# A change to a kernel

A Trainium2 kernel in raw Bass. Each change is traced through the code before it is run; then its result is given, and at the end why.

## The inputs

From the reference program:

~~~python
kernel_name = 'mk_flamingo_gated_d1_seqx_r8_4c9a9f'
~~~

The reference program's inputs, by name, type and shape:

~~~text
x: float32 [4, 256, 256]
ctx_2048: float32 [4, 256, 256]
g_xattn: float32 [1]
g_ffn: float32 [1]
L0_ffn_w_gate_up: float32 [1408, 256]
L0_ffn_w_down: float32 [256, 704]
~~~

## The kernel

This version passes the check below.

~~~python
from contextlib import ExitStack
import concourse.bass as bass
from concourse import mybir
ALU = mybir.AluOpType
ACT = mybir.ActivationFunctionType
AX = mybir.AxisListType
F32 = mybir.dt.float32
BF16 = mybir.dt.bfloat16
P = 128
POST = 7
X_LINKS = 6
START = 1
BANK = 512
RING = 3
UNITS = 6
ORDER = [("early", 0), ("early", 4), ("late", 0), ("early", 8), ("early", 12), ("late", 8)]
O_SLOT = [0, 2, 1, 3]
EARLY_UNITS = [(0,), (1,)]
LATE_UNITS = [(0, 1), (2, 3)]
def score_unit(m, late, u):
    return 3 * (m - 1) + 2 + u if late else 3 * m + u
def W_CHUNKS(w1T, w2T):
    chunks = []
    for first in (0, 4, 8):
        ts = range(first, min(first + 4, 11))
        for c in range(2):
            chunks.append(([lambda g, d, t=t, c=c: g[:, t, c * P:(c + 1) * P] for t in ts],
                           w1T[:, c, ts[0] * P:(ts[-1] + 1) * P], ts[-1] + 1))
    for first in (0, 2, 4):
        chunks.append(([lambda g, d, t=t, i=i: d[:, t, i * P:(i + 1) * P] for i in (first, first + 1) for t in range(2)],
                       w2T[:, first:first + 2, :].rearrange("p c n -> p (c n)"), 13))
    return chunks
def SCALE_CHUNKS(sw1_row, sw2_row):
    return [(range(0, 4), sw1_row[:, 0:4 * P]), (range(4, 8), sw1_row[:, 4 * P:8 * P]),
            (range(8, 11), sw1_row[:, 8 * P:11 * P]), (range(11, 13), sw2_row[:, :])]
ROUND = 1.5 * 2.0**23
QMAX = 127.0
QUANT_EPS = 1e-8
LN_EPS = 1e-5
MASKED = -1e30
def flamingo_gated_block(nc, x, ctx, g_xattn, g_ffn, w_gate_up, w_down, out):
    B, S, D = x.shape
    T = B * S // P
    QT = S // P
    HD = 16
    H = D // HD
    I = w_down.shape[1]
    OT = 2 * I // P
    DT = D // P
    IC = -(-I // P)
    SLOTS = P // HD
    SCALE = float(HD) ** -0.5
    assert QT == 2 and D == 256 and OT * P == 2 * I
    x_t = x.rearrange("b (t p) d -> p (b t) d", p=P)
    ctx_t = ctx.rearrange("b (t p) d -> p (b t) d", p=P)
    out_t = out.rearrange("b (t p) d -> p (b t) d", p=P)
    wgu_t = w_gate_up.rearrange("(t p) d -> p t d", p=P)
    wd_t = w_down.rearrange("(t p) i -> p t i", p=P)
    with ExitStack() as stack:
        def sb(name, shape, dt=F32):
            return stack.enter_context(nc.sbuf_tensor(name, shape, dt))
        def sem(name):
            return stack.enter_context(nc.semaphore(name))
        x_sb = sb("x_sb", [P, T, D])
        ctx_sb = sb("ctx_sb", [P, T, D])
        x1 = sb("x1", [P, T, D])
        wgu_sb = sb("wgu_sb", [P, OT, D])
        wd_sb = sb("wd_sb", [P, DT, IC * P])
        w1T = sb("w1T", [P, DT, OT * P], BF16)
        w2T = sb("w2T", [P, IC, D], BF16)
        sw1_row = sb("sw1_row", [P, OT * P])
        sw2_row = sb("sw2_row", [P, D])
        k_stack = sb("k_stack", [P, T, H, P], BF16)
        q_stack = sb("q_stack", [P, T, H, P], BF16)
        k_perm = x1
        k_parts = sb("k_parts", [P, 2, SLOTS, D], BF16)
        q_parts = sb("q_parts", [P, 2, SLOTS, D], BF16)
        k_rest = sb("k_rest", [P, 2, D])
        q_rest = sb("q_rest", [P, 2, D])
        q_ln = sb("q_ln", [P, 2, D])
        v_aug = sb("v_aug", [P, T, H, 32])
        probs = sb("probs", [P, RING, 1024])
        oT = sb("oT", [P, 4, S])
        att = sb("att", [P, QT, H, HD])
        cen = sb("cen", [P, T, D])
        xq = sb("xq", [P, T, D], BF16)
        xqT = sb("xqT", [P, T, DT, P], BF16)
        ident = sb("ident", [P, P])
        ident_b = sb("ident_b", [P, P], BF16)
        causal_all = sb("causal_all", [P, 4, P], BF16)
        causal_late = sb("causal_late", [P, 2, 2, P], BF16)
        bn1 = sb("bn1", [P, T, 6])
        mv1 = sb("mv1", [P, T, 2])
        bn2 = sb("bn2", [P, QT, 6])
        mv2 = sb("mv2", [P, QT, 2])
        rstd1 = sb("rstd1", [P, T])
        rstd2 = sb("rstd2", [P, T])
        neg_half = sb("neg_half", [P, T])
        neg_one = sb("neg_one", [P, T])
        neg_max = sb("neg_max", [P, T, H])
        nm_rest = sb("nm_rest", [P, T, H])
        nm_parts = sb("nm_parts", [P, 3, T, H], BF16)
        nmT = sb("nmT", [P, 3, P], BF16)
        gates = sb("gates", [P, 2])
        tg = sb("tg", [P, 2])
        rden = sb("rden", [P, QT, H])
        rdg = sb("rdg", [P, QT, H])
        wmax = sb("wmax", [P, OT + DT])
        wscale = sb("wscale", [P, OT + DT])
        winv = sb("winv", [P, OT + DT])
        cmax = sb("cmax", [P, T])
        amp = sb("amp", [P, T])
        sx = sb("sx", [P, T])
        rsx = sb("rsx", [P, T])
        qx = sb("qx", [P, T])
        sx_half = sb("sx_half", [P, T])
        sxx = sb("sxx", [P, T])
        h_unit = sb("h_unit", [P, T])
        h_unit_q = sb("h_unit_q", [P, T])
        hmax = sb("hmax", [P, 2])
        sh = sb("sh", [P, 2])
        shg = sb("shg", [P, 2])
        rsh = sb("rsh", [P, 2])
        qh = sb("qh", [P, 2])
        o_sb = sb("o_sb", [P, 2, D])
        hr = sb("hr", [P, 2, IC * P])
        q_room = q_stack[:, :, :, :].rearrange("p t h r -> p (t h r)")
        hqT = q_room[:, 0:2 * IC * P].rearrange("p (e n) -> p e n", e=2)
        y_sb = q_room[:, 2 * IC * P:2 * IC * P + 4 * D].bitcast(F32).rearrange("p (e n) -> p e n", e=2)
        k_room = k_stack[:, :, :, :].rearrange("p t h r -> p (t h r)").bitcast(F32)
        gu = k_room[:, 0:4 * I].rearrange("p (e n) -> p e n", e=2)
        th = k_room[:, 4 * I:6 * I].rearrange("p (e n) -> p e n", e=2)
        hv = k_room[:, 6 * I:8 * I].rearrange("p (e n) -> p e n", e=2)
        hw = k_room[:, 8 * I:10 * I].rearrange("p (e n) -> p e n", e=2)
        psum = stack.enter_context(nc.psum_tensor("psum", [P, 8 * BANK], F32))
        def banks(first, n, used=None):
            return psum[:, first * BANK:first * BANK + (used or n * BANK)]
        ps_scores = [banks(0, 2), banks(2, 2)]
        ps_q_turn = banks(4, 2).bitcast(BF16).rearrange("p (h r) -> p h r", h=H)
        ps_k_turn = banks(6, 2).bitcast(BF16).rearrange("p (h r) -> p h r", h=H)
        ps_nm = banks(6, 1)[:, 0:3 * P // 2].bitcast(BF16).rearrange("p (c r) -> p c r", c=3)
        ps_w = [banks(4, 1), banks(5, 1)]
        ps_sw = banks(7, 1)
        ps_o = [banks(4, 2), banks(6, 2)]
        ps_att = [o.rearrange("p (t h d) -> p t h d", t=QT, h=H) for o in ps_o]
        ps_x_turn = banks(4, 2, (T - QT) * D // 2).bitcast(BF16).rearrange("p (t c r) -> p t c r", c=DT, r=P)
        ps_x_late = banks(6, 1, QT * D // 2).bitcast(BF16).rearrange("p (t c r) -> p t c r", c=DT, r=P)
        ps_gu = [banks(0, 3, 2 * I), banks(3, 3, 2 * I)]
        ps_h_turn = banks(6, 2, IC * P)
        ps_y = psum[:, 8 * BANK - D:8 * BANK]
        s = {n: sem(n) for n in """x_in x_in_late ctx_in ctx_in_late gates_in wgu_in wd_in nm_rows o_out
            pool_own ident_made q_padded mask_made hr_padded tg_made
            stats1 mean1 rstd1_made q_ready q1_made qr_made q2_made q3_made q_turned q_stacked
            k_permuted k1_made kr_made k2_made k3_made k_copied k_turned k_stacked
            score_ready score_free nm_split nm_turned nmT_made
            w_max w_scaled w_inv w_round w_turned w_taken sw_spread sw_taken
            st_ready st_free probs_ready probs_free v_ready oT_made o_turned o_taken post mean2 cmax_made
            eps2 rstd2_made x_links x_scaled xq_made xq_turned xqT_made
            gu_ready gu_scaled tanh_done hv_made hw_made hmax_made h_scales qh_made hr_made h_turned hqT_made
            y_ready y_scaled o_made o_free""".split()}
        block = stack.enter_context(nc.Block())
        def tile(ap, n):
            return ap[:, bass.ds(n, 1)].squeeze(1) if not isinstance(n, int) else ap[:, n]
        def heads(ap):
            return ap.rearrange("p (h d) -> p h d", d=HD)
        @block.sync
        def _(sp):
            sp.dma_start(x_sb[:, 0:T // 2, :], x_t[:, 0:T // 2, :]).then_inc(s["x_in"], 16)
            sp.dma_start(x_sb[:, T // 2:T, :], x_t[:, T // 2:T, :]).then_inc(s["x_in_late"], 16)
            sp.dma_start(gates[:, 0:1], g_xattn.unsqueeze(0).to_broadcast([P, 1])).then_inc(s["gates_in"], 16)
            sp.dma_start(gates[:, 1:2], g_ffn.unsqueeze(0).to_broadcast([P, 1])).then_inc(s["gates_in"], 16)
            sp.dma_start(wgu_sb[:, :, :], wgu_t).then_inc(s["wgu_in"], 16)
            sp.dma_start(wd_sb[:, :, 0:I], wd_t).then_inc(s["wd_in"], 16)
            sp.wait_ge(s["nmT_made"], 1)
            sp.wait_ge(s["score_ready"], 3 * T)
            for part in range(3):
                row = 5 * HD + part
                sp.dma_start(q_stack[row:row + 1, :, :, :].rearrange("p t h r -> p (t h) r"),
                             nmT[:, part, :]).then_inc(s["nm_rows"], 16)
            with sp.Fori(0, T // 2) as i:
                for e in range(2):
                    n = 2 * i + e
                    sp.wait_ge(s["o_made"], n + 3)
                    sp.dma_start(tile(out_t, n), o_sb[:, e, :]).then_inc(s["o_out"], 16)
                    sp.wait_ge(s["o_out"], 16 * n + 16)
                    sp.sem_inc(s["o_free"], 1)
        @block.gpsimd
        def _(pool):
            own = [0]
            def const(ins):
                ins.then_inc(s["pool_own"], 1)
                own[0] += 1
                pool.wait_ge(s["pool_own"], own[0])
            pool.sem_inc(s["score_free"], 2)
            pool.sem_inc(s["st_free"], 2)
            pool.sem_inc(s["probs_free"], RING)
            pool.sem_inc(s["o_made"], 2)
            pool.sem_inc(s["o_free"], 2)
            for n in ("q_turned", "q3_made", "hr_made", "h_turned", "y_ready", "y_scaled", "oT_made", "o_taken",
                      "o_turned"):
                pool.sem_inc(s[n], START)
            const(pool.memset(neg_half[:, :], -0.5))
            const(pool.memset(neg_one[:, :], -1.0))
            const(pool.memset(k_parts[:, :, 5:8:2, :], 0.0))
            const(pool.memset(k_parts[:, :, 5, 0:3 * H], 1.0))
            pool.memset(q_parts[:, :, 5:8:2, :], 0.0).then_inc(s["q_padded"], 1)
            const(pool.memset(ident[:, :], 0.0))
            const(pool.affine_select(out=ident[:, :], in_=ident[:, :], compare_op=ALU.not_equal, fill=1.0, base=0,
                                     pattern=[[1, P]], channel_multiplier=-1))
            pool.tensor_scalar(ident_b[:, :], ident[:, :], 1.0, None, ALU.mult).then_inc(s["ident_made"], 1)
            def k_split(n, e):
                k, rest = k_perm[:, n], k_rest[:, e]
                if n >= 2:
                    pool.wait_ge(s["k_turned"], n - 1)
                pool.tensor_scalar(k_parts[:, e, 0], k, 1.0, None, ALU.mult).then_inc(s["k1_made"], 1)
                pool.wait_ge(s["k1_made"], n + 1)
                pool.tensor_tensor(rest, k, k_parts[:, e, 0], ALU.subtract).then_inc(s["kr_made"], 1)
                pool.wait_ge(s["kr_made"], n + 1)
                pool.tensor_scalar(k_parts[:, e, 1], rest, 1.0, None, ALU.mult).then_inc(s["k2_made"], 1)
                pool.wait_ge(s["k2_made"], n + 1)
                pool.tensor_tensor(k_parts[:, e, 2], rest, k_parts[:, e, 1], ALU.subtract).then_inc(s["k3_made"], 1)
                pool.wait_ge(s["k3_made"], n + 1)
            def v_copy(n):
                pool.tensor_scalar(v_aug[:, n, :, 0:HD], heads(ctx_sb[:, n]), 1.0, None,
                                   ALU.mult).then_inc(s["v_ready"], 1)
            def rstd(half):
                ts = slice(half * T // 2, (half + 1) * T // 2)
                pool.wait_ge(s["mean1"], (half + 1) * T // 2)
                const(pool.tensor_scalar(rstd1[:, ts], mv1[:, ts, 1], LN_EPS, None, ALU.add))
                pool.tensor_tensor(rstd1[:, ts], rstd1[:, ts], neg_half[:, ts], ALU.pow).then_inc(s["rstd1_made"], 1)
            rstd(0)
            pool.wait_ge(s["k_permuted"], 1)
            k_split(0, 0)
            rstd(1)
            k_split(1, 1)
            const(pool.memset(causal_all[:, :, :], 0.0))
            const(pool.affine_select(out=causal_all[:, :, :], in_=causal_all[:, :, :], compare_op=ALU.is_ge,
                                     fill=MASKED, base=0, pattern=[[0, 4], [-1, P]], channel_multiplier=1))
            const(pool.memset(causal_late[:, :, 0, :], 0.0))
            pool.tensor_scalar(causal_late[:, :, 1, :], causal_all[:, 0:2, :], 1.0, None,
                               ALU.mult).then_inc(s["mask_made"], 1)
            pool.wait_ge(s["k_permuted"], 2)
            k_split(2, 0)
            const(pool.memset(wd_sb[:, :, I:IC * P], ROUND))
            for n in range(3, T):
                k_split(n, n % 2)
                pool.wait_ge(s["w_inv"], 1)
                for t in range(3 * (n - 3), min(3 * (n - 2), OT + DT)):
                    w = wgu_sb[:, t, :] if t < OT else wd_sb[:, t - OT, 0:I]
                    pool.tensor_scalar(w, w, winv[:, t:t + 1], ROUND, ALU.mult, ALU.add).then_inc(s["w_round"], 1)
            assert 3 * (T - 3) >= OT + DT
            const(pool.memset(v_aug[:, :, :, HD:32], 0.0))
            const(pool.memset(v_aug[:, :, :, HD], 1.0))
            for n in range(T):
                v_copy(n)
            pool.memset(hr[:, :, I:IC * P], ROUND).then_inc(s["hr_padded"], 1)
            def rstd_x(b):
                two = slice(QT * b, QT * b + QT)
                pool.wait_ge(s["eps2"], b + 1)
                pool.tensor_tensor(rstd2[:, two], rstd2[:, two], neg_half[:, two], ALU.pow).then_inc(s["rstd2_made"], 1)
            for b in range(B):
                for u, (kind, _) in enumerate(ORDER):
                    pool.wait_ge(s["st_free"], UNITS * b + u + 3)
                    if kind == "early":
                        ap = probs[:, u % RING, :].rearrange("p (h q) -> p h q", h=4)[:, :, 0:P]
                        n_blocks = 4
                    else:
                        ap = probs[:, u % RING, :].rearrange("p (h q) -> p h q", h=8)
                        n_blocks = 8
                    pool.affine_select(out=ap, in_=ap, compare_op=ALU.is_ge, fill=0.0, base=0,
                                       pattern=[[0, n_blocks], [1, P]],
                                       channel_multiplier=-1).then_inc(s["probs_ready"], 1)
                if b > 0:
                    rstd_x(b - 1)
            rstd_x(B - 1)
            def times_up(n, e):
                pool.wait_ge(s["hv_made"], n + 1)
                if n >= 2:
                    pool.wait_ge(s["hr_made"], START + n - 1)
                pool.tensor_tensor(hw[:, e, :], hv[:, e, :], gu[:, e, I:2 * I], ALU.mult).then_inc(s["hw_made"], 1)
            def residual(n, e):
                pool.wait_ge(s["y_scaled"], START + n + 1)
                pool.wait_ge(s["o_free"], n + 1)
                pool.tensor_tensor(o_sb[:, e, :], y_sb[:, e, :], tile(x1, n), ALU.add).then_inc(s["o_made"], 1)
            for n in range(T + 2):
                if n >= 2:
                    residual(n - 2, n % 2)
                if n < T:
                    times_up(n, n % 2)
        @block.scalar
        def _(act):
            halves = [(slice(0, T // 2), "ctx_in"), (slice(T // 2, T), "ctx_in_late")]
            for ts, arrived in halves:
                act.dma_start(ctx_sb[:, ts, :], ctx_t[:, ts, :]).then_inc(s[arrived], 16)
            for ts, arrived in halves:
                act.wait_ge(s[arrived], 16)
                act.copy(k_perm[:, ts, :].rearrange("p t (d h) -> p t d h", h=H),
                         ctx_sb[:, ts, :].rearrange("p t (h d) -> p t d h", d=HD)).then_inc(s["k_permuted"], 1)
            act.wait_ge(s["gates_in"], 32)
            act.activation(tg[:, :], gates[:, :], ACT.Tanh).then_inc(s["tg_made"], 1)
            act.wait_ge(s["q_padded"], 1)
            def q1(n, e):
                act.wait_ge(s["q_ready"], n + 1)
                if not isinstance(n, int) or n >= 2:
                    act.wait_ge(s["q_turned"], START + n - 1)
                act.copy(q_parts[:, e, 0:3], q_ln[:, e].unsqueeze(1).to_broadcast([P, 3, D])).then_inc(s["q1_made"], 1)
            def q2(n, e):
                act.wait_ge(s["qr_made"], n + 1)
                act.copy(q_parts[:, e, 3:5], q_rest[:, e].unsqueeze(1).to_broadcast([P, 2, D])).then_inc(s["q2_made"], 1)
            def stack_q(n):
                act.wait_ge(s["q_turned"], START + n + 1)
                act.copy(tile(q_stack, n), ps_q_turn).then_inc(s["q_stacked"], 1)
            def stack_k(n):
                act.wait_ge(s["k_turned"], n + 1)
                act.copy(tile(k_stack, n), ps_k_turn).then_inc(s["k_stacked"], 1)
            def split_step(n, e):
                if not isinstance(n, int) or n < T - 1:
                    q2(n + 1, 1 - e)
                stack_q(n)
                if not isinstance(n, int) or n < T - 2:
                    q1(n + 2, e)
                if not isinstance(n, int) or n < T - 1:
                    stack_k(n + 1)
            q1(0, 0)
            q2(0, 0)
            q1(1, 1)
            stack_k(0)
            with act.Fori(0, T // 2 - 1) as i:
                for e in range(2):
                    split_step(2 * i + e, e)
            split_step(T - 2, 0)
            split_step(T - 1, 1)
            for c, (_, dst, _) in enumerate(W_CHUNKS(w1T, w2T)):
                act.wait_ge(s["w_turned"], c + 1)
                act.activation(dst, ps_w[c % 2][:, 0:dst.shape[-1]], ACT.Copy, bias=-ROUND).then_inc(s["w_taken"], 1)
            with act.Fori(0, B) as b:
                for u in range(UNITS):
                    n = UNITS * b + u
                    act.wait_ge(s["st_ready"], n + 1)
                    act.wait_ge(s["probs_free"], n + 1)
                    act.activation(probs[:, u % RING, :], ps_scores[u % 2], ACT.Exp, scale=SCALE).then_inc(s["st_free"], 1)
            act.wait_ge(s["xq_turned"], 1)
            act.copy(xqT[:, 0:T - QT, :, :], ps_x_turn).then_inc(s["xqT_made"], 1)
            act.wait_ge(s["xq_turned"], 2)
            act.copy(xqT[:, T - QT:T, :, :], ps_x_late).then_inc(s["xqT_made"], 1)
            def tanh(n, e):
                act.wait_ge(s["gu_scaled"], n + 1)
                if not isinstance(n, int) or n >= 2:
                    act.wait_ge(s["hv_made"], n - 1)
                act.activation(th[:, e, :], gu[:, e, 0:I], ACT.Tanh,
                               scale=sx_half[:, bass.ds(n, 1)]).then_inc(s["tanh_done"], 1)
            def round_h(n, e):
                act.wait_ge(s["qh_made"], n + 1)
                if not isinstance(n, int) or n >= 2:
                    act.wait_ge(s["h_turned"], START + n - 1)
                act.activation(hr[:, e, 0:I], hw[:, e, :], ACT.Copy, scale=qh[:, e:e + 1],
                               bias=ROUND).then_inc(s["hr_made"], 1)
            def take_h(n, e):
                act.wait_ge(s["h_turned"], START + n + 1)
                if not isinstance(n, int) or n >= 2:
                    act.wait_ge(s["y_ready"], START + n - 1)
                act.activation(hqT[:, e, :], ps_h_turn, ACT.Copy, bias=-ROUND).then_inc(s["hqT_made"], 1)
            act.wait_ge(s["hr_padded"], 1)
            tanh(0, 0)
            tanh(1, 1)
            round_h(0, 0)
            take_h(0, 0)
            with act.Fori(1, T // 2) as i:
                for e in range(2):
                    tanh(2 * i + e, e)
                    round_h(2 * i + e - 1, 1 - e)
                    take_h(2 * i + e - 1, 1 - e)
            round_h(T - 1, 1)
            take_h(T - 1, 1)
        @block.vector
        def _(dve):
            for half, arrived in enumerate(("x_in", "x_in_late")):
                ts = range(half * T // 2, (half + 1) * T // 2)
                dve.wait_ge(s[arrived], 16)
                for t in ts:
                    dve.bn_stats(bn1[:, t], x_sb[:, t]).then_inc(s["stats1"], 1)
                for t in ts:
                    dve.wait_ge(s["stats1"], t + 1)
                    dve.bn_aggr(mv1[:, t], bn1[:, t]).then_inc(s["mean1"], 1)
            def ln(n, e):
                if not isinstance(n, int) or n >= 2:
                    dve.wait_ge(s["q2_made"], n - 1)
                m = tile(mv1, n)
                dve.tensor_scalar(q_ln[:, e].rearrange("p (d h) -> p d h", h=H),
                                  tile(x_sb, n).rearrange("p (h d) -> p d h", d=HD), m[:, 0:1], rstd1[:, bass.ds(n, 1)],
                                  ALU.subtract, ALU.mult).then_inc(s["q_ready"], 1)
            def q_remainder(n, e):
                dve.wait_ge(s["q1_made"], n + 1)
                if not isinstance(n, int) or n >= 2:
                    dve.wait_ge(s["q3_made"], START + n - 1)
                dve.tensor_tensor(q_rest[:, e], q_ln[:, e], q_parts[:, e, 0],
                                  ALU.subtract).then_inc(s["qr_made"], 1)
            def q3(n, e):
                dve.wait_ge(s["q2_made"], n + 1)
                dve.tensor_tensor(q_parts[:, e, 6], q_rest[:, e], q_parts[:, e, 3],
                                  ALU.subtract).then_inc(s["q3_made"], 1)
            def copy_k(n, e):
                dve.wait_ge(s["k2_made"], n + 1)
                dve.tensor_copy(k_parts[:, e, 3:7:3], k_parts[:, e, 0].unsqueeze(1).to_broadcast([P, 2, D])).then_inc(
                    s["k_copied"], 1)
                dve.tensor_copy(k_parts[:, e, 4], k_parts[:, e, 1]).then_inc(s["k_copied"], 1)
            def row_max(m, late, half):
                for u in LATE_UNITS[half] if late else EARLY_UNITS[half]:
                    g = score_unit(m, late, u)
                    nh = 4 if late else 8
                    dve.wait_ge(s["score_ready"], g + 1)
                    dve.tensor_reduce(tile(neg_max, m)[:, nh * u:nh * u + nh],
                                      ps_scores[u % 2].rearrange("p (h k) -> p h k", h=nh), AX.X, ALU.max,
                                      negate=True).then_inc(s["score_free"], 1)
            def split_step(n, e):
                if not isinstance(n, int) or n < T - 2:
                    ln(n + 2, e)
                if not isinstance(n, int) or n < T - 1:
                    q3(n + 1, 1 - e)
                    copy_k(n + 1, 1 - e)
                row_max(n, e == 1, 0)
                if not isinstance(n, int) or n < T - 2:
                    q_remainder(n + 2, e)
                row_max(n, e == 1, 1)
            dve.wait_ge(s["rstd1_made"], 1)
            ln(0, 0)
            ln(1, 1)
            q_remainder(0, 0)
            q3(0, 0)
            copy_k(0, 0)
            q_remainder(1, 1)
            dve.wait_ge(s["wgu_in"], 16)
            dve.tensor_reduce(wmax[:, 0:OT], wgu_sb[:, :, :], AX.X, ALU.max,
                              apply_absolute_value=True).then_inc(s["w_max"], 1)
            dve.wait_ge(s["wd_in"], 16)
            dve.tensor_reduce(wmax[:, OT:OT + DT], wd_sb[:, :, 0:I], AX.X, ALU.max,
                              apply_absolute_value=True).then_inc(s["w_max"], 1)
            dve.wait_ge(s["w_max"], 2)
            dve.tensor_scalar(wscale[:, :], wmax[:, :], 1.0 / QMAX, QUANT_EPS, ALU.mult,
                              ALU.max).then_inc(s["w_scaled"], 1)
            dve.wait_ge(s["w_scaled"], 1)
            dve.reciprocal(winv[:, :], wscale[:, :]).then_inc(s["w_inv"], 1)
            dve.wait_ge(s["rstd1_made"], 2)
            with dve.Fori(0, T // 2 - 1) as i:
                for e in range(2):
                    split_step(2 * i + e, e)
            split_step(T - 2, 0)
            split_step(T - 1, 1)
            dve.wait_ge(s["score_free"], 3 * T + 2)
            dve.tensor_copy(nm_parts[:, 0], neg_max[:, :, :]).then_inc(s["nm_split"], 1)
            dve.wait_ge(s["nm_split"], 1)
            dve.tensor_tensor(nm_rest[:, :, :], neg_max[:, :, :], nm_parts[:, 0], ALU.subtract).then_inc(s["nm_split"], 1)
            dve.wait_ge(s["nm_split"], 2)
            dve.tensor_copy(nm_parts[:, 1], nm_rest[:, :, :]).then_inc(s["nm_split"], 1)
            dve.wait_ge(s["nm_split"], 3)
            dve.tensor_tensor(nm_parts[:, 2], nm_rest[:, :, :], nm_parts[:, 1], ALU.subtract).then_inc(s["nm_split"], 1)
            dve.wait_ge(s["nm_turned"], 1)
            dve.tensor_copy(nmT[:, :, :], ps_nm).then_inc(s["nmT_made"], 1)
            for c, (ts, dst) in enumerate(SCALE_CHUNKS(sw1_row, sw2_row)):
                dve.wait_ge(s["sw_spread"], c + 1)
                dve.tensor_copy(dst, ps_sw[:, 0:len(ts) * P]).then_inc(s["sw_taken"], 1)
            dve.wait_ge(s["tg_made"], 1)
            def quantise_x(b):
                two = slice(QT * b, QT * b + QT)
                own = [0]
                def link(ins):
                    ins.then_inc(s["x_links"], 1)
                    own[0] += 1
                    dve.wait_ge(s["x_links"], X_LINKS * b + own[0])
                dve.wait_ge(s["rstd2_made"], b + 1)
                link(dve.tensor_tensor(amp[:, two], cmax[:, two], rstd2[:, two], ALU.mult))
                link(dve.tensor_scalar(sx[:, two], amp[:, two], 1.0 / QMAX, QUANT_EPS, ALU.mult, ALU.max))
                link(dve.reciprocal(rsx[:, two], sx[:, two]))
                link(dve.tensor_tensor(qx[:, two], rstd2[:, two], rsx[:, two], ALU.mult))
                for t in range(QT):
                    dve.tensor_scalar(tile(cen, QT * b + t), tile(cen, QT * b + t), qx[:, QT * b + t:QT * b + t + 1],
                                      ROUND, ALU.mult, ALU.add).then_inc(s["x_links"], 1)
                own[0] += QT
                dve.wait_ge(s["x_links"], X_LINKS * b + own[0])
                dve.tensor_scalar(xq[:, two, :], cen[:, two, :], ROUND, None, ALU.subtract).then_inc(s["xq_made"], 1)
                assert own[0] == X_LINKS
            def attention_out(b):
                own = [0]
                def link(ins):
                    ins.then_inc(s["post"], 1)
                    own[0] += 1
                    dve.wait_ge(s["post"], POST * b + own[0])
                dve.wait_ge(s["probs_free"], UNITS * b + UNITS + RING)
                if b > 0:
                    dve.wait_ge(s["o_turned"], START + QT * b)
                dve.tensor_copy(oT[:, :, :], ps_o[b % 2]).then_inc(s["oT_made"], 1)
                if b > 0:
                    quantise_x(b - 1)
                dve.wait_ge(s["o_turned"], START + QT * b + QT)
                link(dve.reciprocal(rden[:, :, :], ps_att[b % 2][:, :, :, HD]))
                link(dve.tensor_scalar(rdg[:, :, :], rden[:, :, :], tg[:, 0:1], None, ALU.mult))
                dve.tensor_tensor(att[:, :, :, :], ps_att[b % 2][:, :, :, 0:HD],
                                  rdg[:, :, :].unsqueeze(3).to_broadcast([P, QT, H, HD]),
                                  ALU.mult).then_inc(s["o_taken"], 1)
                dve.wait_ge(s["o_taken"], START + b + 1)
                two = slice(QT * b, QT * b + QT)
                link(dve.tensor_tensor(x1[:, two, :], att[:, :, :, :].rearrange("p t h d -> p t (h d)"),
                                       x_sb[:, two, :], ALU.add))
                for t in range(QT):
                    dve.bn_stats(bn2[:, t], tile(x1, QT * b + t)).then_inc(s["post"], 1)
                own[0] += QT
                dve.wait_ge(s["post"], POST * b + own[0])
                for t in range(QT):
                    dve.bn_aggr(mv2[:, t], bn2[:, t]).then_inc(s["mean2"], 1)
                dve.wait_ge(s["mean2"], QT * b + QT)
                dve.tensor_scalar(rstd2[:, two], mv2[:, :, 1], LN_EPS, None, ALU.add).then_inc(s["eps2"], 1)
                for t in range(QT):
                    dve.tensor_scalar(tile(cen, QT * b + t), tile(x1, QT * b + t),
                                      mv2[:, t, 0:1], None, ALU.subtract).then_inc(s["post"], 1)
                own[0] += QT
                dve.wait_ge(s["post"], POST * b + own[0])
                dve.tensor_reduce(cmax[:, two], cen[:, two, :], AX.X, ALU.max,
                                  apply_absolute_value=True).then_inc(s["cmax_made"], 1)
                dve.wait_ge(s["cmax_made"], b + 1)
                assert own[0] == POST
            for b in range(B):
                attention_out(b)
            quantise_x(B - 1)
            dve.tensor_tensor(sxx[:, :], sx[:, :], sx[:, :], ALU.mult).then_inc(s["x_scaled"], 1)
            dve.tensor_scalar(sx_half[:, :], sx[:, :], 0.5, None, ALU.mult).then_inc(s["x_scaled"], 1)
            dve.wait_ge(s["x_scaled"], 2)
            dve.tensor_scalar(h_unit[:, :], sxx[:, :], 0.5, None, ALU.mult).then_inc(s["x_scaled"], 1)
            dve.tensor_scalar(h_unit_q[:, :], sxx[:, :], 0.5 / QMAX, None, ALU.mult).then_inc(s["x_scaled"], 1)
            dve.wait_ge(s["x_scaled"], 4)
            dve.wait_ge(s["sw_taken"], len(SCALE_CHUNKS(sw1_row, sw2_row)))
            def scale_gu(n, e):
                dve.wait_ge(s["gu_ready"], n + 1)
                if not isinstance(n, int) or n >= 2:
                    dve.wait_ge(s["hw_made"], n - 1)
                dve.tensor_tensor(gu[:, e, :], ps_gu[e], sw1_row[:, :], ALU.mult).then_inc(s["gu_scaled"], 1)
            def silu_part(n, e):
                dve.wait_ge(s["tanh_done"], n + 1)
                dve.scalar_tensor_tensor(out=hv[:, e, :], in0=th[:, e, :], scalar=1.0, in1=gu[:, e, 0:I],
                                         op0=ALU.add, op1=ALU.mult).then_inc(s["hv_made"], 1)
            def max_h(n, e):
                dve.wait_ge(s["hw_made"], n + 1)
                dve.tensor_reduce(hmax[:, e:e + 1], hw[:, e, :], AX.X, ALU.max,
                                  apply_absolute_value=True).then_inc(s["hmax_made"], 1)
            def scale_h(n, e):
                dve.wait_ge(s["hmax_made"], n + 1)
                dve.tensor_scalar(sh[:, e:e + 1], hmax[:, e:e + 1], h_unit_q[:, bass.ds(n, 1)], QUANT_EPS, ALU.mult,
                                  ALU.max).then_inc(s["h_scales"], 1)
            def invert_h(n, e):
                if not isinstance(n, int) or n >= 2:
                    dve.wait_ge(s["hr_made"], START + n - 1)
                dve.wait_ge(s["h_scales"], 3 * n + 1)
                dve.reciprocal(rsh[:, e:e + 1], sh[:, e:e + 1]).then_inc(s["h_scales"], 1)
                dve.tensor_scalar(shg[:, e:e + 1], sh[:, e:e + 1], tg[:, 1:2], None,
                                  ALU.mult).then_inc(s["h_scales"], 1)
                dve.wait_ge(s["h_scales"], 3 * n + 3)
                dve.tensor_scalar(qh[:, e:e + 1], rsh[:, e:e + 1], h_unit[:, bass.ds(n, 1)], None,
                                  ALU.mult).then_inc(s["qh_made"], 1)
            def scale_y(n, e):
                dve.wait_ge(s["y_ready"], START + n + 1)
                dve.wait_ge(s["o_made"], n + 1)
                dve.scalar_tensor_tensor(out=y_sb[:, e, :], in0=ps_y, scalar=shg[:, e:e + 1], in1=sw2_row[:, :],
                                         op0=ALU.mult, op1=ALU.mult).then_inc(s["y_scaled"], 1)
            def ffn_step(n, e):
                known = isinstance(n, int)
                if not known or n < T:
                    scale_gu(n, e)
                if not known or 1 <= n <= T:
                    max_h(n - 1, 1 - e)
                if not known or n < T:
                    silu_part(n, e)
                if not known or 1 <= n <= T:
                    scale_h(n - 1, 1 - e)
                if not known or n >= 2:
                    scale_y(n - 2, e)
                if not known or 1 <= n <= T:
                    invert_h(n - 1, 1 - e)
            ffn_step(0, 0)
            ffn_step(1, 1)
            with dve.Fori(1, T // 2) as i:
                for e in range(2):
                    ffn_step(2 * i + e, e)
            ffn_step(T, 0)
            ffn_step(T + 1, 1)
        @block.tensor
        def _(pe):
            pe.wait_ge(s["ident_made"], 1)
            def turn_k(n, e):
                pe.wait_ge(s["k3_made"], n + 1)
                pe.wait_ge(s["k_copied"], 2 * n + 2)
                if not isinstance(n, int) or n > 0:
                    pe.wait_ge(s["k_stacked"], n)
                for h in range(H):
                    last = pe.transpose(ps_k_turn[:, h, :],
                                        k_parts[:, e, :, :].rearrange("p s (d h) -> p (s d) h", h=H)[:, :, h],
                                        ident_b[:, :])
                last.then_inc(s["k_turned"], 1)
            def turn_q(n, e):
                pe.wait_ge(s["q3_made"], START + n + 1)
                if not isinstance(n, int) or n > 0:
                    pe.wait_ge(s["q_stacked"], n)
                for h in range(H):
                    last = pe.transpose(ps_q_turn[:, h, :],
                                        q_parts[:, e, :, :].rearrange("p s (d h) -> p (s d) h", h=H)[:, :, h],
                                        ident_b[:, :])
                last.then_inc(s["q_turned"], 1)
            def scores(m, late, half):
                for u in LATE_UNITS[half] if late else EARLY_UNITS[half]:
                    pe.wait_ge(s["score_free"], score_unit(m, late, u) + 1)
                    nh, nk = (2, 2 * P) if late else (4, P)
                    for bank in range(2):
                        to = ps_scores[u % 2][:, bank * BANK:(bank + 1) * BANK]
                        mask = causal_late[:, :, :, :].rearrange("p a b k -> p (a b k)") if late else \
                            causal_all[:, :, :].rearrange("p a k -> p (a k)")
                        pe.matmul(to, ident_b[:, :], mask, start=True, stop=False, skip_group_check=True)
                        for j in range(nh):
                            h = 2 * nh * u + nh * bank + j
                            if late:
                                keys = k_stack[:, bass.ds(m - 1, 2), h, :]
                            else:
                                keys = tile(k_stack, m)[:, h, :]
                            last = pe.matmul(to[:, j * nk:(j + 1) * nk], tile(q_stack, m)[:, h, :], keys,
                                             start=False, stop=(j == nh - 1), skip_group_check=True)
                    last.then_inc(s["score_ready"], 1)
            def split_step(n, e):
                if not isinstance(n, int) or n < T - 1:
                    turn_q(n + 1, 1 - e)
                else:
                    pe.wait_ge(s["q_stacked"], T)
                scores(n, e == 1, 0)
                if not isinstance(n, int) or n < T - 1:
                    turn_k(n + 1, 1 - e)
                scores(n, e == 1, 1)
            turn_k(0, 0)
            turn_q(0, 0)
            pe.wait_ge(s["mask_made"], 1)
            pe.wait_ge(s["k_stacked"], 1)
            with pe.Fori(0, T // 2 - 1) as i:
                for e in range(2):
                    split_step(2 * i + e, e)
            split_step(T - 2, 0)
            pe.wait_ge(s["k_stacked"], T)
            pe.wait_ge(s["q_stacked"], T)
            scores(T - 1, True, 0)
            def turn_w(c, blocks):
                if c >= 2:
                    pe.wait_ge(s["w_taken"], c - 1)
                for j, blk in enumerate(blocks):
                    last = pe.transpose(ps_w[c % 2][:, j * P:(j + 1) * P], blk, ident[:, :])
                last.then_inc(s["w_turned"], 1)
            def spread(c, ts):
                if c >= 1:
                    pe.wait_ge(s["sw_taken"], c)
                for j, t in enumerate(ts):
                    last = pe.matmul(ps_sw[:, j * P:(j + 1) * P], wscale[:, t:t + 1].to_broadcast([P, P]),
                                     ident[:, :], start=True, stop=True)
                last.then_inc(s["sw_spread"], 1)
            pe.wait_ge(s["w_inv"], 1)
            sw_chunks = SCALE_CHUNKS(sw1_row, sw2_row)
            for c, (blocks, _, rounded) in enumerate(W_CHUNKS(w1T, w2T)):
                pe.wait_ge(s["w_round"], rounded)
                turn_w(c, [blk(wgu_sb, wd_sb) for blk in blocks])
                if c == 1:
                    spread(0, sw_chunks[0][0])
                    scores(T - 1, True, 1)
                if c == 5:
                    pe.wait_ge(s["nm_split"], 4)
                    for part in range(3):
                        last = pe.transpose(ps_nm[:, part, :], nm_parts[:, part].rearrange("p t h -> p (t h)"),
                                            ident_b[:, :])
                    last.then_inc(s["nm_turned"], 1)
                if c > 5:
                    spread(c - 5, sw_chunks[c - 5][0])
            def scores_t(b, u):
                n = UNITS * b + u
                pe.wait_ge(s["st_free"], n + 1)
                kind, first = ORDER[u]
                for j in range(4 if kind == "early" else 8):
                    h = first + j
                    if kind == "early":
                        last = pe.matmul(ps_scores[u % 2][:, j * S:(j + 1) * S], tile(k_stack, QT * b)[:, h, :],
                                         q_stack[:, bass.ds(QT * b, QT), h, :], start=True, stop=True)
                    else:
                        last = pe.matmul(ps_scores[u % 2][:, j * P:(j + 1) * P], tile(k_stack, QT * b + 1)[:, h, :],
                                         tile(q_stack, QT * b + 1)[:, h, :], start=True, stop=True)
                last.then_inc(s["st_ready"], 1)
            def values(b, u):
                n = UNITS * b + u
                pe.wait_ge(s["probs_ready"], n + 1)
                kind, first = ORDER[u]
                for j in range(4 if kind == "early" else 8):
                    h = first + j
                    four, col = h // 4, 32 * (h % 4)
                    at = O_SLOT[four] * S
                    if kind == "early":
                        last = pe.matmul(ps_o[b % 2][col:col + 32, at:at + S], v_aug[:, QT * b, h, :],
                                         probs[:, u % RING, j * S:(j + 1) * S], start=True, stop=False,
                                         tile_position=(0, col), skip_group_check=True)
                    else:
                        last = pe.matmul(ps_o[b % 2][col:col + 32, at + P:at + S], v_aug[:, QT * b + 1, h, :],
                                         probs[:, u % RING, j * P:(j + 1) * P], start=False, stop=True,
                                         tile_position=(0, col), skip_group_check=True)
                last.then_inc(s["probs_free"], 1)
            def turn_o(b):
                pe.wait_ge(s["oT_made"], START + b + 1)
                for t in range(QT):
                    for four in range(4):
                        last = pe.transpose(ps_att[b % 2][:, t, 4 * four:4 * four + 4, :].rearrange("p h d -> p (h d)"),
                                            oT[:, O_SLOT[four], t * P:(t + 1) * P], ident[:, :])
                    last.then_inc(s["o_turned"], 1)
            pe.wait_ge(s["score_free"], 3 * T + 2)
            pe.wait_ge(s["nm_rows"], 48)
            scores_t(0, 0)
            scores_t(0, 1)
            pe.wait_ge(s["w_taken"], len(W_CHUNKS(w1T, w2T)))
            pe.wait_ge(s["sw_taken"], len(sw_chunks))
            pe.wait_ge(s["v_ready"], T)
            for b in range(B):
                for u in range(UNITS):
                    n = UNITS * b + u + 2
                    if n < UNITS * B:
                        scores_t(n // UNITS, n % UNITS)
                    if u == 0 and b > 1:
                        pe.wait_ge(s["o_taken"], START + b - 1)
                    values(b, u)
                    if u == 2 and b > 0:
                        turn_o(b - 1)
            turn_o(B - 1)
            def turn_x(to, ts):
                for i, t in enumerate(ts):
                    for c in range(DT):
                        last = pe.transpose(to[:, i, c, :], xq[:, t, c * P:(c + 1) * P], ident_b[:, :])
                last.then_inc(s["xq_turned"], 1)
            def gate_up(n, e):
                pe.wait_ge(s["gu_scaled"], n - 1) if not isinstance(n, int) or n >= 2 else None
                for at in range(0, 2 * I, BANK):
                    to = min(at + BANK, 2 * I)
                    for c in range(DT):
                        last = pe.matmul(ps_gu[e][:, at:to], tile(xqT, n)[:, c, :], w1T[:, c, at:to],
                                         start=(c == 0), stop=(c == DT - 1))
                last.then_inc(s["gu_ready"], 1)
            def down(n, e):
                pe.wait_ge(s["hr_made"], START + n + 1)
                pe.wait_ge(s["y_scaled"], START + n)
                for c in range(IC):
                    last = pe.transpose(ps_h_turn[:, c * P:(c + 1) * P], hr[:, e, c * P:(c + 1) * P], ident[:, :])
                last.then_inc(s["h_turned"], 1)
                pe.wait_ge(s["hqT_made"], n + 1)
                for c in range(IC):
                    last = pe.matmul(ps_y, hqT[:, e, c * P:(c + 1) * P], w2T[:, c, :],
                                     start=(c == 0), stop=(c == IC - 1), skip_group_check=True)
                last.then_inc(s["y_ready"], 1)
            pe.wait_ge(s["xq_made"], B - 1)
            pe.wait_ge(s["o_taken"], START + B - 1)
            turn_x(ps_x_turn, range(T - QT))
            pe.wait_ge(s["st_free"], UNITS * B + 2)
            pe.wait_ge(s["xqT_made"], 1)
            gate_up(0, 0)
            gate_up(1, 1)
            pe.wait_ge(s["xq_made"], B)
            pe.wait_ge(s["o_taken"], START + B)
            turn_x(ps_x_late, range(T - QT, T))
            pe.wait_ge(s["xqT_made"], 2)
            with pe.Fori(0, T // 2 - 1) as i:
                for e in range(2):
                    gate_up(2 * i + e + 2, e)
                    down(2 * i + e, e)
            down(T - 2, 0)
            down(T - 1, 1)
_INS = ["x", "ctx_2048", "g_xattn", "g_ffn", "L0_ffn_w_gate_up", "L0_ffn_w_down"]
_OUTS = [((4, 256, 256), "float32")]
def kernel(**inputs):
    import numpy as _np
    import concourse.bacc as _bacc
    from concourse import mybir as _mybir
    from concourse.bass_utils import run_bass_kernel_spmd as _run
    nc = _bacc.Bacc("TRN2", target_bir_lowering=False, num_devices=1)
    arrays, args = {}, []
    for name in _INS:
        a = _np.ascontiguousarray(inputs[name])
        arrays[f"in_{name}_dram"] = a
        args.append(nc.dram_tensor(f"in_{name}_dram", a.shape, _mybir.dt.from_np(a.dtype), kind="ExternalInput").ap())
    for i, (shape, dtype) in enumerate(_OUTS):
        dt = _mybir.dt.from_np(_np.dtype(dtype))
        args.append(nc.dram_tensor(f"out_{i}_dram", shape, dt, kind="ExternalOutput").ap())
    flamingo_gated_block(nc, *args)
    r = _run(nc, [arrays], core_ids=[0])
    return r.results[0]["out_0_dram"]
~~~

## The check

Each version is built for the chip and then run in the instruction-level simulator with its race detector on. The run must end, and the outputs must be finite and agree with the reference within bounds. A version can fail by a data race, a semaphore race, a deadlock, NaN or inf, wrong values, a read of memory that it has not written, or a refusal by the build. The simulator fills memory that was never written with NaN and refuses most reads of bytes that still belong to an earlier tile.

## Change 1, to the kernel above

~~~diff
--- before.py
+++ after.py
@@ -314,22 +314,23 @@
                 act.wait_ge(s["k_turned"], n + 1)
                 act.copy(tile(k_stack, n), ps_k_turn).then_inc(s["k_stacked"], 1)
             def split_step(n, e):
-                if not isinstance(n, int) or n < T - 1:
-                    q2(n + 1, 1 - e)
-                stack_q(n)
-                if not isinstance(n, int) or n < T - 2:
+                known = isinstance(n, int)
+                if not known or n < T - 2:
                     q1(n + 2, e)
-                if not isinstance(n, int) or n < T - 1:
+                if not known or n < T - 1:
+                    stack_q(n + 1)
+                if not known or n < T - 2:
+                    q2(n + 2, e)
+                if not known or n < T - 1:
                     stack_k(n + 1)
             q1(0, 0)
             q2(0, 0)
-            q1(1, 1)
-            stack_k(0)
-            with act.Fori(0, T // 2 - 1) as i:
+            split_step(-1, 1)
+            with act.Fori(0, T // 2 - 2) as i:
                 for e in range(2):
                     split_step(2 * i + e, e)
-            split_step(T - 2, 0)
-            split_step(T - 1, 1)
+            for n in range(T - 4, T):
+                split_step(n, n % 2)
             for c, (_, dst, _) in enumerate(W_CHUNKS(w1T, w2T)):
                 act.wait_ge(s["w_turned"], c + 1)
                 act.activation(dst, ps_w[c % 2][:, 0:dst.shape[-1]], ACT.Copy, bias=-ROUND).then_inc(s["w_taken"], 1)
@@ -413,22 +414,26 @@
                                       ps_scores[u % 2].rearrange("p (h k) -> p h k", h=nh), AX.X, ALU.max,
                                       negate=True).then_inc(s["score_free"], 1)
             def split_step(n, e):
-                if not isinstance(n, int) or n < T - 2:
-                    ln(n + 2, e)
-                if not isinstance(n, int) or n < T - 1:
-                    q3(n + 1, 1 - e)
-                    copy_k(n + 1, 1 - e)
-                row_max(n, e == 1, 0)
-                if not isinstance(n, int) or n < T - 2:
+                known = isinstance(n, int)
+                if not known or n < T - 2:
                     q_remainder(n + 2, e)
-                row_max(n, e == 1, 1)
+                if not known or n >= 0:
+                    row_max(n, e == 1, 0)
+                if not known or n < T - 2:
+                    q3(n + 2, e)
+                if not known or n < T - 3:
+                    ln(n + 3, 1 - e)
+                if not known or n >= 0:
+                    row_max(n, e == 1, 1)
+                if not known or n < T - 2:
+                    copy_k(n + 2, e)
             dve.wait_ge(s["rstd1_made"], 1)
             ln(0, 0)
             ln(1, 1)
             q_remainder(0, 0)
             q3(0, 0)
             copy_k(0, 0)
-            q_remainder(1, 1)
+            split_step(-1, 1)
             dve.wait_ge(s["wgu_in"], 16)
             dve.tensor_reduce(wmax[:, 0:OT], wgu_sb[:, :, :], AX.X, ALU.max,
                               apply_absolute_value=True).then_inc(s["w_max"], 1)
@@ -441,11 +446,11 @@
             dve.wait_ge(s["w_scaled"], 1)
             dve.reciprocal(winv[:, :], wscale[:, :]).then_inc(s["w_inv"], 1)
             dve.wait_ge(s["rstd1_made"], 2)
-            with dve.Fori(0, T // 2 - 1) as i:
+            with dve.Fori(0, T // 2 - 2) as i:
                 for e in range(2):
                     split_step(2 * i + e, e)
-            split_step(T - 2, 0)
-            split_step(T - 1, 1)
+            for n in range(T - 4, T):
+                split_step(n, n % 2)
             dve.wait_ge(s["score_free"], 3 * T + 2)
             dve.tensor_copy(nm_parts[:, 0], neg_max[:, :, :]).then_inc(s["nm_split"], 1)
             dve.wait_ge(s["nm_split"], 1)
@@ -626,6 +631,7 @@
                     turn_q(n + 1, 1 - e)
                 else:
                     pe.wait_ge(s["q_stacked"], T)
+                pe.wait_ge(s["k_stacked"], n + 1)
                 scores(n, e == 1, 0)
                 if not isinstance(n, int) or n < T - 1:
                     turn_k(n + 1, 1 - e)
@@ -633,7 +639,6 @@
             turn_k(0, 0)
             turn_q(0, 0)
             pe.wait_ge(s["mask_made"], 1)
-            pe.wait_ge(s["k_stacked"], 1)
             with pe.Fori(0, T // 2 - 1) as i:
                 for e in range(2):
                     split_step(2 * i + e, e)
~~~

### Trace

1. Hunks in order.
   - ACT `split_step(n, e)` becomes `q1(n+2)`, `stack_q(n+1)`, `q2(n+2)`, `stack_k(n+1)`. The prologue becomes `q1(0)`, `q2(0)`, `split_step(-1, 1)`, the Fori covers `T // 2 - 2`, and the tail covers `range(T - 4, T)`. Touched: `q_parts`, `q_stack`, `k_stack`, banks 4-7.
   - DVE `split_step` becomes `q_remainder(n+2)`, first `row_max`, `q3(n+2)`, `ln(n+3)`, second `row_max`, `copy_k(n+2)`. Touched: `q_ln`, `q_rest`, `q_parts` slot 6, `k_parts` slots 3, 4 and 6, `neg_max`.
   - The DVE prologue swaps `q_remainder(1, 1)` for `split_step(-1, 1)`.
   - The DVE loop limits change like ACT's.
   - PE `split_step` gains `pe.wait_ge(s["k_stacked"], n + 1)`.
   - PE loses `pe.wait_ge(s["k_stacked"], 1)` before its loop.

2. Coverage. The shape (4, 256, 256) gives T = 8. ACT: n = -1 does q1(1), stack_q(0), q2(1), stack_k(0). The Fori has 2 trips, so n = 0..3, and the tail is n = 4..7. q1 and q2 reach tile 7 at n = 5; stack_q and stack_k reach 7 at n = 6; n = 7 is empty. DVE: ln gets 0 and 1, then 2 at n = -1, and 7 at n = 4 (`n < T - 3`). q_remainder, q3 and copy_k reach 7 at n = 5. `row_max` runs for 0..7, so `score_free` ends at 24 + 2. Slot parity: tile n+2 uses e, tile n+3 uses 1-e, and `split_step(-1, 1)` gives tile 1 slot 1. Every tile is handled once with its own slot.

3. Can `ln(2, 0)` read an unmade `rstd1`? It now precedes `dve.wait_ge(s["rstd1_made"], 2)`. It reads column 2, in the first half (0..3), covered by the wait for 1. Pool's `rstd(1)` writes columns 4..7 only. The first second-half read is ln(4) at n = 1, after the wait for 2.

4. `q_ln` reuse. ln(2) overwrites slot 0, read by q1(0) and q_remainder(0). It waits `q2_made >= 1`, and q2(0) waited `qr_made >= 1`, which came after `q1_made >= 1`. In a middle trip n = 3, ln(6) waits `q2_made >= 5`, meaning q2(4) is done. Both readers are finished.

5. `q_rest` and `q_parts`.
   - q_remainder(2) overwrites `q_rest` slot 0; `q3_made >= START + 1 = 2` means q3(0) finished, and q3(0) waited q2(0), the other reader.
   - q1(2) overwrites slots 0:3 after `q_turned >= 2`, meaning turn_q(0) is done; that turn followed q3(0), hence q_remainder(0).
   - q2(2) overwrites slots 3:5, whose readers are turn_q(0) and q3(0). q2(2) follows q1(2)'s wait on ACT, and `qr_made >= 3` carries q3(0).
   - q3(2) writes slot 6 after `q2_made >= 3`, which carries turn_q(0). The same wait covers its read of `q_rest` written by the same engine, since q2 waited on `qr_made`. The Trainium skill's VectorE page says back-to-back issue does not make such a read safe, so this semaphore path is what matters.

6. `k_parts`. copy_k(2) writes slots 3, 4 and 6 of half 0, which turn_k(0) reads. It waits `k2_made >= 3`; Pool's k_split(2) reached that only after `k_turned >= 1`. In the other direction, k_split(2) overwriting slot 0 needs turn_k(0), which waited `k_copied >= 2`, so copy_k(0) had read it. No gap.

7. `k_stack` for scores. Formerly the q2 of a later tile followed `stack_k(n)` in ACT order, so turn_q carried it. Now q2(n+1) sits before `stack_k(n)`. Does scores(n) lose its guard? The added `pe.wait_ge(s["k_stacked"], n + 1)` stands directly before the first scores: 1 at n = 0, 4 at n = 3, 7 at n = 6. Late scores read tiles m-1 and m, both within the count. The removed wait for 1 is subsumed at n = 0. Tile 7 keeps its waits for T. `q_stack` tile n is covered by turn_q(n+1)'s `q_stacked >= n + 1`.

8. PSUM. turn_q(n+1) writes banks 4-5 after `q_stacked >= n + 1`; turn_k(n+1) writes banks 6-7 after `k_stacked >= n + 1`; ACT reads each after the turn's count. `ps_w` and `ps_sw` begin after both counts reach T. `ps_scores` stays under `score_free`/`score_ready`, with PE and DVE unit order unchanged.

9. Deadlock in the prologue. q1(0), q_remainder(0), q2(0), q3(0), copy_k(0) feed turn_k(0), then turn_q(0) (`q3_made >= 2`). q1(1) needs ln(1). stack_q(0) needs `q_turned >= 2`: turn_q(0), met. Then q2(1) needs q_remainder(1), which needs q1(1): met. DVE's q3(1) waits q2(1): met. ln(2) needs q2(0). copy_k(1) needs k_split(1), with no `k_turned` wait; its `rstd(1)` needs `mean1 >= 8`, already posted. DVE then finishes `w_inv` without PE or ACT.

10. Trip n = 0. PE turn_q(1) needs q3(1) and stack_q(0): met. scores(0,0) needs stack_k(0): met. q1(2) and q_remainder(2) have ln(2) and q3(0). stack_q(1) needs turn_q(1): met, so q2(2), then q3(2) after `row_max`. turn_k(1) needs copy_k(1). The second `row_max` gets scores(0,1). copy_k(2) needs turn_k(0).

11. Trip n = 1. q1(3) needs ln(3), issued in DVE trip 0. PE turn_q(2) needs q3(2), then scores(1) needs `k_stacked >= 2`, from ACT trip 0. Units 2 and 3 need `score_free` 3 and 4, from both tile 0 row maxima. turn_k(2) needs copy_k(2), already ahead. Units 4 and 5 need 5 and 6, from the first late `row_max`. Generally DVE trip n-1's q3(n+1) needs ACT trip n-1's q2(n+1), which needs turn_q(n) at the start of PE trip n-1, which needs q3(n) from DVE trip n-2. Each edge goes to an earlier position; no cycle.

12. Last trips. n = 6: turn_q(7) has q3(7) from DVE n = 5, turn_k(7) has copy_k(7), and k_split(7) needs `k_turned >= 6`. Pool's `w_inv` wait was met before the DVE loop. ACT n = 6 stacks tile 7, then takes weights. It drains.

13. Semaphore starts. Could DVE's q3 counts meet a wait without Pool's START? q3(0) follows q2(0), after ACT's `q_padded` wait, which Pool posts after its `sem_inc` calls. turn_q follows q3(0), so `q_turned` is ordered too. Each stage posts in one engine's order.

14. Operand legality: no new operands, only moved calls; the new register wait matches existing waits on expressions. The largest Fori tile index is ln at 3 + 3 = 6, in bounds. The riskiest new access is PE reading `k_stack` tile n, closed by the added `k_stacked` wait. The forecast is that the run ends with correct values.

Verdict before the run: it passes the check (chance of passing: 95 in 100).

### Result

The version passed the check.

## Why change 1 passed

A near version failed with a data race:

~~~text
RaceCondition: Single-core race (core 0)
READ(k_stack) without proper synchronization with prior op WRITE(k_stack) which is Activation instruction #15, but this READ is only synchronized with Activation instructions through #14.
Prior Instruction I-408 : ACT TensorCopy out=[dt.bfloat16@k_stack_set:R[Activation_tmp_409][[16384, 128], [1, 2048]]] in=[dt.bfloat16@psum_set+6144:[[8192, 128], [1, 2048]]]  update:S[k_stacked]++1
[cut]
~~~

From that version to this one:

~~~diff
--- before.py
+++ after.py
@@ -632,4 +632,5 @@
                 else:
                     pe.wait_ge(s["q_stacked"], T)
+                pe.wait_ge(s["k_stacked"], n + 1)
                 scores(n, e == 1, 0)
                 if not isinstance(n, int) or n < T - 1:
@@ -639,5 +640,4 @@
             turn_q(0, 0)
             pe.wait_ge(s["mask_made"], 1)
-            pe.wait_ge(s["k_stacked"], 1)
             with pe.Fori(0, T // 2 - 1) as i:
                 for e in range(2):
~~~

The weak point is PE's first read of `k_stack` tile n in `split_step`. The deciding rule comes from the code: a `k_stack` read needs a wait chain reaching past `stack_k(n)` on ACT.

In the earlier kernel ACT ran `stack_k(n)` before `q2(n + 1)`. PE's `turn_q(n + 1)` waits for q3(n + 1), which waits for q2(n + 1), so it carried the stack copy too. That covered tile 0 as well, so the explicit wait for 1 was redundant; tile 7, which has no later turn, had its own wait for T.

The change makes ACT's order q1, `stack_q`, q2, `stack_k`, so q2(n + 1) now directly precedes `stack_k(n)`. `turn_q(n + 1)` then proves nothing about that copy. The added `pe.wait_ge(s["k_stacked"], n + 1)` before `scores(n, e == 1, 0)` closes it: 1 at n = 0, 2 at n = 1, 7 at n = 6. Tile 7 keeps `pe.wait_ge(s["k_stacked"], T)`.

The near version kept the wait for 1 ahead of the loop and had no `k_stacked` wait before the first scores of each later trip. Its message names an ACT copy into `k_stack` as Activation #15, with reads synchronized through #14: one instruction short, matching q2 just before `stack_k`. The destination's register offset puts the write inside the Fori, so tile 1, written in ACT's trip n = 0, is likely; the message as printed does not name the tile or the PE instruction. The simulator pass does not settle chip behaviour.

The trace in hindsight. The forecast was right. Step 7 decided it: it found that q2 now sits before `stack_k`, so `turn_q` no longer carries the copy, and named the added `k_stacked` wait as the guard, the same line the near version lacks. The pass settles, for the simulator, the prologue and loop deadlock questions of steps 9 to 12 and the slot reuse of steps 4 to 6. No step rested on left-out lines.

To carry over. When instructions are reordered on an engine whose queue order silently carried a dependency, find each consumer that relied on a later instruction's semaphore to cover an earlier one. Check that it now waits on the producer's own semaphore, or has another wait chain reaching past the producer, at the right count for every loop trip.
